# A change to a kernel

A Trainium2 kernel in raw Bass. Each change is traced through the code before it is run; then its result is given, and at the end why.

## The inputs

From the reference program:

~~~python
kernel_name = 'mk_decoder_preln_d1_seqx_r8_5c9738'
~~~

The reference program's inputs, by name, type and shape:

~~~text
x: float32 [4, 512, 128]
ctx_1024: float32 [4, 77, 128]
L0_attn_Wu: float32 [256, 128]
L0_attn_bu: float32 [256]
L0_attn_Wv: float32 [256, 128]
L0_attn_bv: float32 [256]
L0_attn_Wo: float32 [128, 256]
L0_attn_bo: float32 [128]
L0_attn_zero: float32 [8, 1]
L0_attn_pos: float32 [8, 255]
L0_xattn_Wq: float32 [128, 16, 64]
L0_xattn_Wk: float32 [128, 16, 64]
L0_xattn_Wv: float32 [128, 16, 64]
L0_xattn_Wo: float32 [16, 64, 128]
L0_xattn_proj: float32 [128, 64]
L0_ffn_router_w: float32 [8, 128]
L0_ffn_w_gate: float32 [8, 256, 128]
L0_ffn_w_up: float32 [8, 256, 128]
L0_ffn_w_down: float32 [8, 128, 256]
~~~

## The kernel

This version passes the check below. Parts that the changes do not touch are left out, as marked.

~~~python
import concourse.bass as bass
from concourse import mybir
from contextlib import ExitStack
F32 = mybir.dt.float32
F32R = mybir.dt.float32r
BF16 = mybir.dt.bfloat16
I32 = mybir.dt.int32
U32 = mybir.dt.uint32
ALU = mybir.AluOpType
ACT = mybir.ActivationFunctionType
AX = mybir.AxisListType
P = 128
NB = 4
POS = 512
TPB = POS // P
TILES = NB * TPB
# ... lines 17 to 19 left out
H, DH, M = 16, 64, 128
HA = P + 2
G = 4
# ... lines 23 to 25 left out
E, HID = 8, 256
TOKENS = NB * POS
TOPK = 2
CAP = TOKENS
ROW = P + 2
# ... lines 31 to 33 left out
RING = 8
# ... lines 35 to 37 left out
EARLY = 2 * RING
# ... lines 39 to 45 left out
def decoder_kernel(nc, x, ctxT, wuv, bu, bv, woaT, bo, coef, wk, wv, wq, wo, projT, router, wgu, wd,
                   out, xs, ys):
    with ExitStack() as ctx:
        def sb(name, shape, dt=F32, stack=ctx):
            return stack.enter_context(nc.sbuf_tensor(name, shape, dt))
        def sem(name):
            return ctx.enter_context(nc.semaphore(name))
        X = sb("X", [P, TILES, P])
# ... lines 54 to 64 left out
        stats = sb("stats", [P, TILES, 6])
        moments = sb("moments", [P, TILES, 2])
        moments_b = sb("moments_b", [P, TPB, 2])
        rstd = sb("rstd", [P, TPB])
        l_diff = sb("l_diff", [P, TPB])
        var_eps = sb("var_eps", [P, TPB])
        p_mhalf = sb("p_mhalf", [P, TILES])
        iota_e = sb("iota_e", [P, E])
        tri = sb("tri", [P, E, E])
        before = sb("before", [P, P], BF16)
# ... lines 75 to 80 left out
        base = sb("base", [P, E])
# ... lines 82 to 84 left out
        with ExitStack() as first:
# ... lines 86 to 108 left out
            v_hist = sa("v_hist", [P, NB, 2, POS])
            u_sb = sa("u_sb", [P, 2, POS])
            ln1 = sa("ln1", [P, 9, TILES])
            p_half = sa("p_half", [P, TILES])
# ... lines 113 to 119 stand in the diff
        top_v = sb("top_v", [P, TPB, 8])
        top_i = sb("top_i", [P, TPB, 8], U32)
        top_f = sb("top_f", [P, TPB, TOPK])
        chosen = sb("chosen", [P, TPB, TOPK, E])
        taken = sb("taken", [P, TPB, E], BF16)
# ... lines 125 to 131 stand in the diff
        t_end = sb("t_end", [1, E])
        t_start = sb("t_start", [1, E])
        t_jump = sb("t_jump", [1, E])
        t_skip = sb("t_skip", [1, E])
# ... lines 136 to 140 left out
        xb = sb("xb", [P, XRING, ROW])
# ... lines 142 to 145 left out
        with ExitStack() as second:
# ... lines 147 to 150 left out
            rden = sc("rden", [P, 2, TPB])
        y_back = sb("y_back", [P, NB, TOPK, POS])
        bank = [ctx.enter_context(nc.psum_tensor(f"bank{i}", [P, POS], F32)) for i in range(2)]
        num = ctx.enter_context(nc.psum_tensor("num", [P, TPB, POS], F32))
        bank += [num[:, i, :] for i in range(4)]
        bank += [ctx.enter_context(nc.psum_tensor(f"bank{i}", [P, POS], F32)) for i in (6, 7)]
        bank = [b if i in (2, 3, 4, 5) else b[:, :] for i, b in enumerate(bank)]
        uv_bank, kv_bank, ks_bank, o_bank, t_bank = bank[0:2], bank[2:4], bank[4:6], bank[6], bank[7]
# ... lines 159 to 186 left out
        z_full, relu_done, q_done = map(sem, ("z_full", "relu_done", "q_done"))
        num_done, rden_done, att_done = sem("num_done"), sem("rden_done"), sem("att_done")
        tb_full = sem("tb_full")
        ln3_stats, ln3_moments, ln3_step, y3_done, y3T_done, y3_twice = map(
            sem, ("ln3_stats", "ln3_moments", "ln3_step", "y3_done", "y3T_done", "y3_twice"))
        logits_full, silu_w_done, rank_full = sem("logits_full"), sem("silu_w_done"), sem("rank_full")
        route = sem("route")
        dest_done, sent = sem("dest_done"), sem("sent")
        table_step = sem("table_step")
        ld_xb = [sem(f"ld_xb{j}") for j in range(XRING)]
        tx_full, xT_done = sem("tx_full"), sem("xT_done")
        gu_full, silu_done, hid_done = sem("gu_full"), sem("silu_done"), sem("hid_done")
        dn_full, yo_done = sem("dn_full"), sem("yo_done")
        y_sent = [sem(f"y_sent{j}") for j in range(XRING)]
        ld_y = [sem(f"ld_y{n}") for n in range(NB)]
# ... lines 202 to 214 left out
        def batch(t, n):
            return t[:, n, :] if isinstance(n, int) else t[:, bass.ds(n, 1), :].rearrange("p a c -> p (a c)")
        def tile_of(n, t):
            return X[:, TPB * n + t, :] if isinstance(n, int) else \
                X[:, bass.ds(n * TPB + t, 1), :].rearrange("p a c -> p (a c)")
        xs_blocks = xs.rearrange("(a p) c -> p a c", p=P)
# ... lines 221 to 223 left out
        FILL_ROWS = xs_blocks.shape[1]
        CONSTS = 18 + RING
        WARM = 6
        FIRST = 3
# ... lines 228 to 240 stand in the diff
        FILLS = 3 * 16
        ROWS_EARLY, WORDS_EARLY, USED, ROWS_LATE, WORDS_LATE = 11, 14, 19, 32, 35
        LN1_STEPS = 10
        gu_bank, tx_bank, dn_bank = bank[0:2], bank[2:4], bank[4:6]
        def turned_x(s, j):
            return (t_bank, o_bank)[s][:, 0:P] if s < 2 else tx_bank[j % 2][:, 0:P]
        def wait_past(eng, semaphore, value):
            if not isinstance(value, int) or value > 0:
                eng.wait_ge(semaphore, value)
# ... lines 250 to 254 left out
        def wait_alone(eng, semaphore, value):
            eng.wait_ge(semaphore, value)
            if not isinstance(value, int):
                eng.sem_inc(waits_passed, 1)
# ... lines 259 to 279 left out
        def _(sp):
            for g in range(NG):
                part = slice(G // 2 * g, G // 2 * (g + 1))
                sp.dma_start(wk_sb[:, part, :], wk[:, part, :]).then_inc(ld_wk[g], 16)
            for i in range(2):
                part = slice(G * i, G * (i + 1))
                sp.dma_start(wv_sb[:, part, :], wv[:, part, :]).then_inc(ld_wvo[i], 16)
                sp.dma_start(wo_sb[0:DH, part, 0:P], wo[0:DH, part, :]).then_inc(ld_wvo[i], 16)
                sp.dma_start(wo_sb[DH:P, part, P:2 * P], wo[DH:P, part, :]).then_inc(ld_wvo[i], 16)
            sp.dma_start(wuv_sb[:, :], wuv).then_inc(ld_wuv, 16)
            sp.dma_start(X[:, TPB:2 * TPB, :], x_view[1, :, :, :]).then_inc(ld_x[1], 16)
            for dst, src in ((bias_v[:, :], bv), (bias_u[:, :], bu)):
                sp.dma_start(dst, src).then_inc(ld_bias, 16)
            sp.dma_start(wq_sb[:, :, :], wq).then_inc(ld_wq, 16)
            for n in range(2, NB):
                sp.dma_start(X[:, TPB * n:TPB * (n + 1), :], x_view[n, :, :, :]).then_inc(ld_x[n], 16)
            for dst, src in ((coef_sb[:, :, :], coef), (router_sb[:, :], router)):
                sp.dma_start(dst, src).then_inc(ld_small, 16)
            sp.dma_start(bias_o[:, :], bo).then_inc(ld_biaso, 16)
            sp.dma_start(woa_sb[:, :, :], woaT).then_inc(ld_woa, 16)
            sp.wait_ge(consts, CONSTS)
            for a in range(0, FILL_ROWS, 43):
                sp.dma_start(xs_blocks[:, a:a + 43, :],
                             pad_row[:, :].unsqueeze(1).broadcast_to([P, 43, ROW])).then_inc(filled, 16)
            sp.wait_ge(wq_lo_done, NG)
            sp.wait_ge(o_full, NB)
            sp.wait_ge(ks_free, UNITS * NB)
            sp.dma_start(wd_sb[:, :, :], wd).then_inc(ld_wd, 16)
            rows_at = {}
            wgu_rows = wgu.rearrange("e p c -> (e p c)").rearrange("(r c) -> r c", r=E * CAP)
            def read_rows(first, last):
                for s in range(first, last):
                    rows_at[s] = sp.value_load(table[0:1, s:s + 1]).with_bounds(min_val=0, max_val=PAD_ROW)
            def load_rows(s):
                if s >= XRING:
                    sp.wait_ge(y_sent[s % XRING], s // XRING * 16)
                sp.dma_start(xb[:, s % XRING, :], xs[bass.ds(rows_at[s], P), :]).then_inc(ld_xb[s % XRING], 16)
            def load_weights(s):
                if s >= WRING:
                    sp.wait_ge(gu_full, s - WRING + 1)
                at = (rows_at[s] & ((E - 1) * CAP)).with_bounds(min_val=0, max_val=(E - 1) * CAP)
                sp.dma_start(wgu_sb[:, s % WRING, :], wgu_rows[bass.ds(at, CAP), :].rearrange("(p a) c -> p (a c)", p=P)
                             ).then_inc(ld_wgu[s % WRING], 16)
            sp.wait_ge(table_step, ROWS_EARLY)
            read_rows(0, AHEAD)
            for s in range(FIRST):
                load_weights(s)
            read_rows(AHEAD, WRING)
            sp.wait_ge(sent, 16 * TOPK * TPB * (NB - 1))
            for s in range(FIRST - 1):
                load_rows(s)
            for s in range(FIRST, WRING):
                load_weights(s)
                load_rows(s - 1)
            load_rows(WRING - 1)
            for s in range(WRING, EARLY):
                if s % AHEAD == 0:
                    read_rows(s, s + AHEAD)
                load_rows(s)
                load_weights(s)
            sp.wait_ge(table_step, ROWS_LATE)
            read_rows(EARLY, EARLY + XRING)
            for s in range(EARLY, EARLY + 2):
                load_weights(s)
            sp.wait_ge(sent, 16 * TOPK * TPB * NB)
            for s in range(EARLY, EARLY + 2):
                load_rows(s)
            for s in range(EARLY + 2, RUN):
                if s >= EARLY + XRING:
                    read_rows(s, s + 1)
                load_weights(s)
                load_rows(s)
            for j in (*range(RUN % XRING, XRING), *range(RUN % XRING)):
                sp.wait_ge(y_sent[j], len(range(j, RUN, XRING)) * 16)
            for n in range(NB):
                sp.dma_start(y_back[:, n, :, :].rearrange("p k c -> p (k c)"), ys_view[n, :, :]).then_inc(ld_y[n], 16)
            for n in range(NB):
                sp.wait_ge(add_step, 2 * (n + 1))
                sp.dma_start(out_view[n, :, :, :], X[:, TPB * n:TPB * (n + 1), :]).then_inc(stored, 16)
            sp.wait_ge(stored, 16 * NB)
        @block.gpsimd
        def _(pool):
# ... lines 362 to 378 left out
            const(g.affine_select(out=ident[:, :], in_=ident[:, :], compare_op=ALU.not_equal, fill=1.0,
                                  base=0, pattern=[[-1, P]], channel_multiplier=1))
            const(g.memset(vw[:, :, :, P:P + 1], 1.0))
            const(g.iota(pad_row[:, P:P + 1].bitcast(I32), [[1, 1]], base=NO_DEST, channel_multiplier=0))
            const(g.affine_select(out=tri[:, :, :], in_=tri[:, :, :], compare_op=ALU.is_ge, fill=0.0,
                                  base=0, pattern=[[1, E], [-1, E]], channel_multiplier=0))
            const(g.affine_select(out=before[:, :], in_=before[:, :], compare_op=ALU.is_gt, fill=0.0,
                                  base=0, pattern=[[1, P]], channel_multiplier=-1))
# ... lines 387 to 395 left out
            def ln1_chain(tiles, before):
                mean, var = moments[:, tiles, 0], moments[:, tiles, 1]
                steps = [
# ... lines 399 to 410 left out
                for i, step in enumerate(steps):
                    pool.wait_ge(ln1_step, before + i)
                    step().then_inc(ln1_step, 1)
# ... lines 414 to 417 left out
            def ln_rstd(var_ap, step_sem, count):
                g.tensor_scalar(var_eps[:, :], var_ap, LN_EPS, None, ALU.add).then_inc(step_sem, 1)
                pool.wait_ge(step_sem, count + 1)
                g.tensor_tensor(rstd[:, :], var_eps[:, :], p_mhalf[:, 0:TPB], ALU.pow).then_inc(step_sem, 1)
# ... lines 422 to 424 left out
            def shortcut(n):
                pool.wait_ge(ln1_step, LN1_STEPS * (n + 1) + 2)
                pool.wait_ge(xn_done, TPB * (n + 1))
                for i in range(TPB * n, TPB * (n + 1)):
                    g.tensor_scalar(X[:, i, :], X[:, i, :], ln1[:, ONE_RSTD, i:i + 1], ln1[:, SHIFT, i:i + 1],
                                    ALU.mult, ALU.add).then_inc(shortcut_done, 1)
# ... lines 431 to 433 left out
                g.tensor_tensor(X[:, TPB * n:TPB * (n + 1), :], X[:, TPB * n:TPB * (n + 1), :],
                                bias_o[:, :].unsqueeze(1).broadcast_to([P, TPB, P]), ALU.add).then_inc(biased, 1)
# ... lines 436 to 441 left out
                if n + 2 < NB:
                    scales(n + 2)
            pool.wait_ge(filled, FILLS)
# ... lines 445 to 455 stand in the diff
            def scatter(m, t):
                if t == 0:
                    pool.wait_ge(dest_done, m + 1)
                    pool.sem_inc(waits_passed, 1)
                    wait_alone(pool, y3_twice, m + 1)
# ... lines 461 to 468 stand in the diff
                        ln2(NB - 1)
                    if m is not None and k == POOL_NORM:
                        third_norm(m)
                    for t in range(TPB):
                        if m is not None and k == SCATTER[t]:
                            scatter(m, t)
            def last_routing():
                third_norm(NB - 1)
            over_batches(pool, attention, last_routing)
            def send(s, j, turn):
                wait_alone(pool, yo_done, s + 1)
                g.indirect_dma_start(
                    out=ys, out_offset=bass.IndirectOffsetOnAxis(ap=xb[:, s % XRING, P:P + 1].bitcast(I32), axis=0),
                    in_=yo[:, s % XRING, :], in_offset=None, bounds_check=NO_DEST - 1, oob_is_err=False).then_inc(y_sent[s % XRING], 16)
            pipeline(pool, [(2, send)], beside={5: [lambda t=t: scatter(NB - 1, t) for t in range(TPB)]})
        @block.scalar
        def _(act):
# ... lines 486 to 488 left out
            act.dma_start(X[:, 0:TPB, :], x_view[0, :, :, :]).then_inc(ld_x[0], 16)
            act.dma_start(ctxT_sb[:, :], ctxT).then_inc(ld_ctx, 16)
            a.preload_act_table(ACT.Silu)
            def copy(dst, src, **kw):
                return a.activation(dst, src, ACT.Copy, **kw)
            for g in range(NG):
                act.wait_ge(wk_full, g + 1)
                copy(key_hi[:, POS * g:POS * (g + 1)], fold_bank[g], scale=RATIO).then_inc(wk_hi_done, 1)
            act.wait_ge(ld_ctx, 16)
            copy(ctxT_hi[:, :], ctxT_sb[:, :]).then_inc(ctx_hi_done, 1)
            for g in range(NG):
                act.wait_ge(wvo_full, g + 1)
                copy(wvo_hi[:, POS * g:POS * (g + 1)], fold_bank[g]).then_inc(wvo_hi_done, 1)
            act.wait_ge(consts, CONSTS)
            def y2T_high(n):
                act.wait_ge(t_full, t_job("y2", n) + 1)
                copy(y2T_hi[:, n, :], t_bank).then_inc(y2T_hi_done, 1)
            def wq_high(g):
                act.wait_ge(wq_full, g + 1)
                copy(feat_hi[:, POS * g:POS * (g + 1)], uv_bank[0], scale=RATIO).then_inc(wq_hi_done, 1)
            for n in range(NB):
                def values(i):
# ... lines 511 to 514 left out
                    copy(vw[:, i % 2, :, 0:P], kv_bank[1][0:CTX, :].rearrange("p (h d) -> p h d", h=G)).then_inc(vw_done, 1)
                def keep_kvw(u):
                    act.wait_ge(ks_full, UNITS * n + u + 1)
                    copy(kvw_sb[:, n, 2 * HA * u:2 * HA * (u + 1)], ks_bank[u % 2][:, 0:2 * HA]).then_inc(ks_free, 1)
# ... lines 519 to 522 left out
                copy(xnT[:, :], t_bank).then_inc(t_free, 1)
# ... lines 524 to 546 left out
            act.wait_ge(wq_lo_done, NG)
            def turned_rows(m):
                act.wait_ge(tb_full, m + 1)
# ... lines 550 to 556 stand in the diff
            def attention(n, m):
                for k in range(H):
                    f = n * H + k
                    act.wait_ge(z_full, f + 1)
                    wait_past(act, q_done, f - 1)
                    a.activation(relu_z[:, k % 2, :], z_bank[k % 2], ACT.Relu).then_inc(relu_done, 1)
                    wait_past(act, num_done, (f - 3) * TPB)
                    act.wait_ge(relu_done, f + 1)
                    if f == 0:
                        act.wait_ge(o_prod, NB)
# ... lines 567 to 577 stand in the diff
                copy(xT[:, j % 2, :], turned_x(s, j)).then_inc(xT_done, 1)
            def gate(s, j, turn):
                act.wait_ge(gu_full, s + 1)
# ... lines 581 to 585 left out
            pipeline(act, [(0, keep_x), (1, gate), (2, weigh)], beside={
                3: [lambda: turned_rows(NB - 1)],
                4: [lambda: second_rows(NB - 1)],
                5: [lambda: second_silu(NB - 1)]})
        @block.vector
        def _(dve):
# ... lines 592 to 594 left out
            def first_moments(n):
                dve.wait_ge(ld_x[n], 16)
                for t in range(TPB * n, TPB * (n + 1)):
                    v.bn_stats(stats[:, t, :], X[:, t, :]).then_inc(stats_done, 1)
                dve.wait_ge(stats_done, TPB * (n + 1))
                for t in range(TPB * n, TPB * (n + 1)):
                    v.bn_aggr(moments[:, t, :], stats[:, t, :]).then_inc(moments_done, 1)
            def wk_low(g):
                dve.wait_ge(wk_hi_done, g + 1)
                part = slice(POS * g, POS * (g + 1))
                lo(key_lo[:, part], fold_bank[g], key_hi[:, part], RATIO).then_inc(wk_lo_done, 1)
            def wvo_low(g):
                dve.wait_ge(wvo_hi_done, g + 1)
                part = slice(POS * g, POS * (g + 1))
                lo(wvo_lo[:, part], fold_bank[g], wvo_hi[:, part]).then_inc(wvo_lo_done, 1)
# ... lines 610 to 621 left out
            def first_norm(n):
# ... lines 623 to 625 left out
                for t in range(TPB * n, TPB * (n + 1)):
                    v.tensor_scalar(xn[:, t % TPB, :], X[:, t, :], moments[:, t, 0:1], ln1[:, SCALE, t:t + 1],
                                    ALU.subtract, ALU.mult).then_inc(xn_done, 1)
            first_norm(0)
            steps = [0]
# ... lines 631 to 633 left out
            def residual(n):
                dve.wait_ge(o_full, n + 1)
                dve.wait_ge(biased, n + 1)
                part = X[:, TPB * n:TPB * (n + 1), :].rearrange("p t c -> p (t c)")
                v.tensor_tensor(part, part, o_bank, ALU.add).then_inc(o_free, 1)
                dve.wait_ge(o_free, n + 1)
                for t in range(TPB):
                    v.bn_stats(stats[:, t, :], X[:, TPB * n + t, :]).then_inc(ln2_stats, 1)
                dve.wait_ge(ln2_stats, TPB * (n + 1))
                for t in range(TPB):
                    v.bn_aggr(moments_b[:, t, :], stats[:, t, :]).then_inc(ln2_moments, 1)
            def second_norm(n):
                dve.wait_ge(ln2_step, 2 * (n + 1))
                for t in range(TPB):
                    v.tensor_scalar(y2[:, t, :], X[:, TPB * n + t, :], moments_b[:, t, 0:1], rstd[:, t:t + 1],
                                    ALU.subtract, ALU.mult).then_inc(y2_done, 1)
            def y2T_low(n):
                dve.wait_ge(y2T_hi_done, n + 1)
                lo(y2T_lo[:, n, :], t_bank, y2T_hi[:, n, :]).then_inc(t_free, 1)
            def wq_low(g):
                dve.wait_ge(wq_hi_done, g + 1)
                part = slice(POS * g, POS * (g + 1))
                lo(feat_lo[:, part], uv_bank[0], feat_hi[:, part], RATIO).then_inc(wq_lo_done, 1)
            def keys(n, i):
# ... lines 658 to 661 left out
                v.tensor_scalar(kp[:, i % 2, :], kv_bank[0][0:CTX, :], 0.0, RELU_EPS, ALU.max, ALU.add).then_inc(kp_done, 1)
# ... lines 663 to 665 left out
            for n in range(NB):
                def convolve(m):
                    for j in range(2):
                        if m == n:
                            conv(v.tensor_scalar(acc[:, n % 2, j, :], v_hist[:, 0, j, :], coef_sb[:, j, m:m + 1], None, ALU.mult))
                        else:
                            dve.wait_ge(conv_step, steps[0] - 1)
# ... lines 673 to 706 left out
                dve.wait_ge(conv_step, steps[0])
                v.tensor_tensor(acc[:, n % 2, :, :], acc[:, n % 2, :, :], u_sb[:, :, :], ALU.mult).then_inc(o_prod, 1)
            v.memset(l_diff[:, :], 0.0).then_inc(route, 1)
            def over(ap, dim, shape):
                return ap.unsqueeze(dim).broadcast_to(shape)
            logits = o_bank[:, 0:TPB * E].rearrange("p (t e) -> p t e", e=E)
            rank = o_bank[:, 64:64 + TPB * E].rearrange("p (t e) -> p t e", e=E)
            total = o_bank[:, 128:128 + E]
            tcount = [0]
            def table_steps(first, count, start, stop):
                for make, wait in blocks_table(first, count)[start:stop]:
                    if wait and tcount[0]:
                        dve.wait_ge(table_step, tcount[0])
                    tcount[0] += 1
                    make().then_inc(table_step, 1)
            o = slice(0, 1)
            def blocks_table(first, count):
                steps = []
                def tstep(make, wait=True):
                    steps.append((make, wait))
                early = first == 0
                sh = [1, count, E]
                ge = t_ge[o, :, 0:count, :]
                index = seq[o, 0:count]
                tstep(lambda: v.scalar_tensor_tensor(t_cnt[o, :], base[o, :], 0.0 if early else float(P - 1), cap_e[o, :],
# ... lines 732 to 756 left out
                tstep(lambda: v.tensor_reduce(t_sum[o, 1, 0:count // RING],
                                              t_sum[o, 0, 0:count].rearrange("p (a b) -> p a b", b=RING), AX.X, ALU.add))
                tstep(lambda: v.tensor_copy(word_of[o, words], t_sum[o, 1, 0:count // RING]))
                assert len(steps) == (WORDS_EARLY if early else WORDS_LATE - USED)
                if early:
                    tstep(lambda: v.tensor_tensor(t_start[o, :], t_end[o, :], t_nb[o, :], ALU.subtract), False)
                    tstep(lambda: v.tensor_scalar(t_tmp[o, :], t_end[o, :], float(EARLY), None, ALU.min), False)
                    tstep(lambda: v.scalar_tensor_tensor(t_used[o, 0:E], t_start[o, :], float(EARLY), t_tmp[o, :], ALU.min, ALU.subtract))
                    tstep(lambda: v.tensor_tensor(t_skip[o, :], t_used[o, 0:E], t_used[o, 1:E + 1], ALU.subtract))
                    tstep(lambda: v.tensor_scalar(t_first[o, :], t_used[o, 0:1], -float(P), None, ALU.mult), False)
                    assert len(steps) == USED
                return steps
            def denominators(f):
# ... lines 770 to 872 stand in the diff
                9: [lambda: table_steps(EARLY, LATE, 13, 16)]})
            for n in range(NB):
                dve.wait_ge(ld_y[n], 16)
                part = X[:, TPB * n:TPB * (n + 1), :].rearrange("p t c -> p (t c)")
                for k in range(TOPK):
                    v.tensor_tensor(part, part, y_back[:, n, k, :], ALU.add).then_inc(add_step, 1)
# ... lines 879 to 881 left out
        def _(pe):
            def transposes(dst, srcs):
                for i, src in enumerate(srcs):
                    last = nc.tensor.transpose(dst[:, P * i:P * (i + 1)], src, ident[:, :])
                return last
# ... lines 887 to 910 left out
            def mixer_out(n):
# ... lines 912 to 916 left out
                for t in range(TPB):
                    part = slice(P * t, P * (t + 1))
# ... lines 919 to 922 left out
            def y2_back(n):
                pe.wait_ge(y2_done, TPB * (n + 1))
                turn("y2", n)
                transposes(t_bank, [y2[:, t, :] for t in range(TPB)]).then_inc(t_full, 1)
            for n in range(NB):
                c_hi, c_lo = (c[:, CTX * n:CTX * (n + 1)] for c in (ctxT_hi, ctxT_lo))
                def context(i):
                    f = NG * n + i
                    part = slice(POS * i, POS * (i + 1))
# ... lines 932 to 935 left out
                    split_matmul(kv_bank[0][0:CTX, :], c_hi, c_lo, key_hi[:, part], key_lo[:, part]).then_inc(kp_full, 1)
# ... lines 937 to 940 left out
                    split_matmul(kv_bank[1][0:CTX, :], c_hi, c_lo, wvo_hi[:, part], wvo_lo[:, part]).then_inc(vw_full, 1)
# ... lines 942 to 959 left out
                transposes(t_bank, [xn[:, t, :] for t in range(TPB)]).then_inc(t_full, 1)
# ... lines 961 to 993 left out
            def features(n, h):
                wait_past(pe, relu_done, n * H + h - 1)
                part = slice(M * h, M * (h + 1))
                split_matmul(z_bank[h % 2], feat_hi[:, part], feat_lo[:, part], batch(y2T_hi, n), batch(y2T_lo, n)
                             ).then_inc(z_full, 1)
            def numerators(n, h):
                f = n * H + h
                pe.wait_ge(q_done, f + 1)
                kvw_h = batch(kvw_sb[:, :, HA * h:HA * (h + 1)], n)
                for t in range(TPB):
                    part = slice(P * t, P * (t + 1))
                    if t % 2 == 0:
                        wait_past(pe, att_done, (f - 2) * TPB + t + 2)
                    nc.tensor.matmul(num[:, 2 * (h % 2) + t // 2, HA * (t % 2):HA * (t % 2 + 1)], q[:, h % 4, part], kvw_h,
# ... lines 1008 to 1014 stand in the diff
                for t in range(TPB):
                    last = nc.tensor.matmul(o_bank[:, E * t:E * (t + 1)], y3T[:, P * t:P * (t + 1)], router_sb[:, :],
                                            start=t == 0, stop=t == TPB - 1, skip_group_check=True)
                last.then_inc(logits_full, 1)
            def ranks(m):
                pe.wait_ge(route, m * ROUTE_STEPS + TAKEN_STEP + 1)
                nc.tensor.matmul(o_bank[:, 64:64 + TPB * E], before[:, :], taken[:, :, :].rearrange("p t e -> p (t e)"),
                                 start=True, stop=False, skip_group_check=True)
                for t in range(TPB):
                    if t + 1 < TPB:
                        nc.tensor.matmul(o_bank[:, 64 + E * (t + 1):64 + E * TPB].rearrange("p (a e) -> p a e", e=E), ones_bf[:, :],
                                         taken[:, t, :].unsqueeze(1).broadcast_to([P, TPB - 1 - t, E]),
# ... lines 1027 to 1029 left out
                last.then_inc(rank_full, 1)
            def attention(n, m):
                for k in range(H):
                    features(n, k)
                    if k >= LAG:
                        numerators(n, k - LAG)
                    elif m is not None:
                        numerators(m, k - LAG + H)
                    if m is None:
                        if k == PE_MIXER:
                            mixer_out(NB - 1)
                        if k == PE_Y2:
                            y2_back(NB - 1)
# ... lines 1043 to 1053 stand in the diff
                words[:] = [pe.value_load(word_of[0:1, bass.ds(w, 1)]) if not isinstance(w, int) or 0 <= w < BLOCKS // RING
                            else None for w in (i - 1, i)]
            def last_routing():
                for h in range(H - LAG, H):
                    if h == H - 1:
                        pe.wait_ge(table_step, WORDS_EARLY)
                        load_experts(0)
                    numerators(NB - 1, h)
            over_batches(pe, attention, last_routing)
            pe.wait_ge(ld_wd, 16)
            def turn_x(s, j, turn, offset):
                pe.wait_ge(ld_xb[s % XRING], s // XRING * 16 + 16)
                wait_past(pe, xT_done, s - 1)
                if s == 2:
                    pe.wait_ge(att_done, (NB * H - 1) * TPB)
                nc.tensor.transpose(turned_x(s, j), xb[:, s % XRING, 0:P], ident[:, :]).then_inc(tx_full, 1)
            def gate_up(s, j, turn, offset):
# ... lines 1071 to 1073 left out
                for c in range(2 * HID // P):
                    part = slice(P * c, P * (c + 1))
# ... lines 1076 to 1078 left out
            def down(s, j, turn, offset):
# ... lines 1080 to 1082 left out
                for c in range(2):
                    part = slice(P * c, P * (c + 1))
# ... lines 1085 to 1095 left out
            pipeline(pe, [(0, turn_x), (1, gate_up), (2, down)], next_experts, beside={
# ... lines 1097 to 1099 left out
                late=lambda: pe.wait_ge(table_step, WORDS_LATE))
# ... lines 1101 to 1135 left out
~~~

## The check

Each version is built for the chip and then run in the instruction-level simulator with its race detector on. The run must end, and the outputs must be finite and agree with the reference within bounds. A version can fail by a data race, a semaphore race, a deadlock, NaN or inf, wrong values, a read of memory that it has not written, or a refusal by the build. The simulator fills memory that was never written with NaN and refuses most reads of bytes that still belong to an earlier tile.

## Change 1, to the kernel above

~~~diff
--- before.py
+++ after.py
@@ -113,7 +113,7 @@
             p_mone = sa("p_mone", [P, TILES])
         V_EPS, RSTD, STD, RMS, INV, SCALE, ONE_RSTD, NEG_SHIFT, SHIFT = range(9)
         wd_sb = sb("wd_sb", [P, E, HID])
-        rows = sb("rows", [P, TOPK, TPB, ROW])
+        rows = sb("rows", [P, 2, TOPK, TPB, ROW])
         y3T = sb("y3T", [P, POS])
         l_inv = sb("l_inv", [P, TPB])
         l_silu = sb("l_silu", [P, TPB])
@@ -125,7 +125,7 @@
         slot_e = sb("slot_e", [P, TPB, E])
         slot_k = sb("slot_k", [P, TPB, TOPK, E])
         slot_f = sb("slot_f", [P, TPB, TOPK])
-        slot_i = sb("slot_i", [P, TPB, TOPK], I32)
+        slot_i = sb("slot_i", [P, 2, TPB, TOPK], I32)
         t_cnt = sb("t_cnt", [1, E], I32)
         t_nb = sb("t_nb", [1, E])
         t_prod = sb("t_prod", [1, E, E])
@@ -228,13 +228,10 @@
         PE_MIXER, PE_Y2, ACT_Y2, DVE_Y2, POOL_LN2 = 2, 6, 6, 3, 2
         POOL_NORM = 3
         SCATTER = (10, 11, 12, 13)
-        DVE_NORM = 0
         DVE_NEXT = 1
-        DVE_ROUTE = (3, 3, 3, 3, 3, 4, 4, 4)
-        DVE_TABLE = 5
-        ACT_Y3 = 5
-        ACT_SECOND = 8
-        PE_Y3, PE_LOGITS, PE_RANKS = 5, 6, 8
+        ACT_Y3, ACT_TWICE, ACT_SECOND = (5, 7), (5, 9), (8, 11)
+        PE_Y3, PE_LOGITS, PE_RANKS = (5, 7), (6, 8), (8, 11)
+        DVE_TABLE = (5, 2)
         ROUTE_STEPS = 21
         TAKEN_STEP, DIFF_STEP = 11, 13
         NEVER_ZERO = -1e-30
@@ -445,11 +442,11 @@
             def third_norm(m):
                 wait_alone(pool, ln3_moments, m * TPB + TPB)
                 g.tensor_scalar(var_eps[:, :], moments_b[:, :, 1], LN_EPS, None, ALU.add).then_inc(ln3_step, 1)
-                if not isinstance(m, int) or m > 0:
-                    wait_alone(pool, sent, m * 16 * TOPK * TPB)
+                if m > 1:
+                    wait_alone(pool, sent, (m - 1) * 16 * TOPK * TPB)
                 pool.wait_ge(ln3_step, m * 2 + 1)
                 g.tensor_tensor(rstd[:, :], var_eps[:, :], p_mhalf[:, 0:TPB], ALU.pow).then_inc(ln3_step, 1)
-                g.tensor_copy(rows[:, :, :, P].bitcast(I32),
+                g.tensor_copy(rows[:, m % 2, :, :, P].bitcast(I32),
                               batch4(dest, m).rearrange("p a k t -> p (a k) t")).then_inc(dest_done, 1)
             def batch4(t, m):
                 return t[:, m:m + 1, :, :] if isinstance(m, int) else t[:, bass.ds(m, 1), :, :]
@@ -461,8 +458,8 @@
                     wait_alone(pool, route, m * ROUTE_STEPS + ROUTE_STEPS + 1)
                 for k in range(TOPK):
                     g.indirect_dma_start(
-                        out=xs, out_offset=bass.IndirectOffsetOnAxis(ap=slot_i[:, t, k:k + 1], axis=0),
-                        in_=rows[:, k, t, :], in_offset=None).then_inc(sent, 16)
+                        out=xs, out_offset=bass.IndirectOffsetOnAxis(ap=slot_i[:, m % 2, t, k:k + 1], axis=0),
+                        in_=rows[:, m % 2, k, t, :], in_offset=None).then_inc(sent, 16)
             def attention(n, m):
                 for k in range(H):
                     if m is None and k == POOL_LN2:
@@ -550,7 +547,7 @@
                 copy(y3T[:, :], t_bank).then_inc(y3T_done, 1)
             def second_rows(m):
                 act.wait_ge(y3_done, m * TPB + TPB)
-                copy(rows[:, 1, :, 0:P], rows[:, 0, :, 0:P]).then_inc(y3_twice, 1)
+                copy(rows[:, m % 2, 1, :, 0:P], rows[:, m % 2, 0, :, 0:P]).then_inc(y3_twice, 1)
             def second_silu(m):
                 act.wait_ge(route, m * ROUTE_STEPS + DIFF_STEP + 1)
                 a.activation(l_silu[:, :], l_diff[:, :], ACT.Silu).then_inc(silu_w_done, 1)
@@ -567,11 +564,14 @@
                     copy(q[:, k % 4, :], relu_z[:, k % 2, :], bias=RELU_EPS).then_inc(q_done, 1)
                     if m is None and k == ACT_Y2:
                         y2T_high(NB - 1)
-                    if m is not None and k == ACT_Y3:
-                        turned_rows(m)
-                        second_rows(m)
-                    if m is not None and k == ACT_SECOND:
-                        second_silu(m)
+                    if m is not None:
+                        late = m < NB - 2
+                        if k == ACT_Y3[late]:
+                            turned_rows(m)
+                        if k == ACT_TWICE[late]:
+                            second_rows(m)
+                        if k == ACT_SECOND[late]:
+                            second_silu(m)
             over_batches(act, attention, lambda: None)
             def keep_x(s, j, turn):
                 act.wait_ge(tx_full, s + 1)
@@ -770,103 +770,190 @@
                 dve.wait_ge(num_done, f * TPB + TPB)
                 banks = num[:, 2 * (f % 2):2 * (f % 2) + 2, 0:2 * HA].rearrange("p b (t c) -> p b t c", t=2)
                 v.reciprocal(rden[:, f % 2, :].rearrange("p (b t) -> p b t", t=2), banks[:, :, :, P]).then_inc(rden_done, 1)
-            def weighted_sum(n, h):
+            def weighted_sum(n, h, t):
                 f = n * H + h
                 banks = num[:, 2 * (f % 2):2 * (f % 2) + 2, 0:2 * HA].rearrange("p b (t c) -> p b t c", t=2)
-                if f == 0:
-                    denominators(0)
-                dve.wait_ge(rden_done, f + 1)
-                for t in range(TPB):
-                    wait_past(dve, att_done, (f - 1) * TPB + t + 1)
-                    v.scalar_tensor_tensor(tile_of(n, t), banks[:, t // 2, t % 2, 0:P], rden[:, f % 2, t:t + 1], tile_of(n, t),
-                                           ALU.mult, ALU.add).then_inc(att_done, 1)
-                    if t == DVE_NEXT and f + 1 < NB * H:
-                        denominators(f + 1)
-            def third_moments(m):
-                wait_alone(dve, att_done, m * H * TPB + H * TPB)
-                for t in range(TPB):
-                    v.bn_stats(stats[:, t, :], tile_of(m, t)).then_inc(ln3_stats, 1)
+                if t == 0:
+                    if f == 0:
+                        denominators(0)
+                    dve.wait_ge(rden_done, f + 1)
+                wait_past(dve, att_done, (f - 1) * TPB + t + 1)
+                v.scalar_tensor_tensor(tile_of(n, t), banks[:, t // 2, t % 2, 0:P], rden[:, f % 2, t:t + 1], tile_of(n, t),
+                                       ALU.mult, ALU.add).then_inc(att_done, 1)
+                if t == DVE_NEXT and f + 1 < NB * H:
+                    denominators(f + 1)
+            def third_stats(m, t):
+                wait_alone(dve, att_done, (m + 1) * H * TPB)
+                v.bn_stats(stats[:, t, :], tile_of(m, t)).then_inc(ln3_stats, 1)
+            def third_moments(m, t):
                 wait_alone(dve, ln3_stats, m * TPB + TPB)
-                for t in range(TPB):
-                    v.bn_aggr(moments_b[:, t, :], stats[:, t, :]).then_inc(ln3_moments, 1)
-            def third_norm(m):
+                v.bn_aggr(moments_b[:, t, :], stats[:, t, :]).then_inc(ln3_moments, 1)
+            def third_norm(m, t):
                 dve.wait_ge(ln3_step, m * 2 + 2)
-                for t in range(TPB):
-                    v.tensor_scalar(rows[:, 0, t, 0:P], tile_of(m, t), moments_b[:, t, 0:1], rstd[:, t:t + 1],
-                                    ALU.subtract, ALU.mult).then_inc(y3_done, 1)
-            def routing(m):
-                count = [0]
-                def step(make, wait=True):
-                    if wait:
-                        wait_alone(dve, route, m * ROUTE_STEPS + count[0] + 1)
-                    count[0] += 1
-                    make().then_inc(route, 1)
-                kk, ke, e3 = [P, TPB, TOPK], [P, TPB, TOPK, E], [P, TPB, E]
-                def top():
-                    dve.wait_ge(logits_full, m + 1)
+                v.tensor_scalar(rows[:, m % 2, 0, t, 0:P], tile_of(m, t), moments_b[:, t, 0:1], rstd[:, t:t + 1],
+                                ALU.subtract, ALU.mult).then_inc(y3_done, 1)
+            kk, ke, e3 = [P, TPB, TOPK], [P, TPB, TOPK, E], [P, TPB, E]
+            def before_step(m, step):
+                wait_alone(dve, route, m * ROUTE_STEPS + step + 1)
+            def top(m, t):
+                dve.wait_ge(logits_full, m + 1)
+                v.max(top_v[:, t, :], logits[:, t, :]).then_inc(route, 1)
+            def top_index(m, t):
+                before_step(m, TPB)
+                v.max_index(top_i[:, t, :], top_v[:, t, :], logits[:, t, :]).then_inc(route, 1)
+            def top_number(m):
+                before_step(m, 8)
+                v.tensor_copy(top_f[:, :, :], top_i[:, :, 0:TOPK]).then_inc(route, 1)
+            def choose(m):
+                before_step(m, 9)
+                v.tensor_tensor(chosen[:, :, :, :], over(top_f[:, :, :], 3, ke),
+                                iota_e[:, :].unsqueeze(1).unsqueeze(1).broadcast_to(ke), ALU.is_equal).then_inc(route, 1)
+            def take(m):
+                before_step(m, 10)
+                v.tensor_tensor(taken[:, :, :], chosen[:, :, 0, :], chosen[:, :, 1, :], ALU.add).then_inc(route, 1)
+            def difference(m):
+                v.tensor_tensor(l_diff[:, :], top_v[:, :, 1], top_v[:, :, 0], ALU.subtract).then_inc(route, 1)
+            def never_zero(m):
+                before_step(m, 12)
+                v.tensor_scalar(l_diff[:, :], l_diff[:, :], NEVER_ZERO, None, ALU.min).then_inc(route, 1)
+            def inverse(m):
+                before_step(m, 13)
+                v.reciprocal(l_inv[:, :], l_diff[:, :]).then_inc(route, 1)
+            def slots(m):
+                dve.wait_ge(rank_full, m + 1)
+                v.tensor_tensor(slot_e[:, :, :], rank, over(base[:, :], 1, e3), ALU.add).then_inc(route, 1)
+            def slots_chosen(m):
+                before_step(m, 15)
+                v.tensor_tensor(slot_k[:, :, :, :], chosen[:, :, :, :], over(slot_e[:, :, :], 2, ke), ALU.mult).then_inc(route, 1)
+            def places(m):
+                before_step(m, 16)
+                v.tensor_reduce(slot_f[:, :, :], slot_k[:, :, :, :], AX.X, ALU.add).then_inc(route, 1)
+            def second_weight(m):
+                dve.wait_ge(silu_w_done, m + 1)
+                v.tensor_tensor(rows[:, m % 2, 1, :, P + 1], l_silu[:, :], l_inv[:, :], ALU.mult).then_inc(route, 1)
+            def counts(m):
+                v.tensor_tensor(base[:, :], base[:, :], total, ALU.add).then_inc(route, 1)
+            def first_weight(m):
+                before_step(m, 18)
+                v.tensor_scalar(rows[:, m % 2, 0, :, P + 1], rows[:, m % 2, 1, :, P + 1], -1.0, 1.0, ALU.mult, ALU.add).then_inc(route, 1)
+            def place_numbers(m):
+                before_step(m, 17)
+                v.tensor_copy(slot_i[:, m % 2, :, :], slot_f[:, :, :]).then_inc(route, 1)
+            def beside_late(m, k, t):
+                if k == 0:
+                    third_stats(m, t)
+                if k == 1 and t < 2:
+                    third_moments(m, 2 * t)
+                    third_moments(m, 2 * t + 1)
+                if k == 2:
+                    third_norm(m, t)
+                if k == 5 and t >= 2:
+                    top(m, 2 * t - 4)
+                    top(m, 2 * t - 3)
+                if k == 6 and t < 2:
+                    top_index(m, 2 * t)
+                    top_index(m, 2 * t + 1)
+                if (k, t) == (6, 2):
+                    top_number(m)
+                if (k, t) == (6, 3):
+                    choose(m)
+                if (k, t) == (7, 0):
+                    take(m)
+                if (k, t) == (7, 1):
+                    difference(m)
+                if (k, t) == (7, 2):
+                    never_zero(m)
+                if (k, t) == (7, 3):
+                    inverse(m)
+                if (k, t) == (9, 0):
+                    slots(m)
+                if (k, t) == (9, 1):
+                    slots_chosen(m)
+                if (k, t) == (9, 2):
+                    places(m)
+                if (k, t) == (9, 3):
+                    second_weight(m)
+                    counts(m)
+                if (k, t) == (10, 0):
+                    first_weight(m)
+                    place_numbers(m)
+            def beside_last(m, k, t):
+                if (k, t) == (0, TPB - 1):
+                    for i in range(TPB):
+                        third_norm(m, i)
+                if (k, t) == (3, 3):
+                    for i in range(TPB):
+                        top(m, i)
+                    for i in range(TPB):
+                        top_index(m, i)
+                    top_number(m)
+                if (k, t) == (4, 0):
+                    choose(m)
+                if (k, t) == (4, 1):
+                    take(m)
+                    difference(m)
+                if (k, t) == (4, 2):
+                    never_zero(m)
+                if (k, t) == (4, 3):
+                    inverse(m)
+                    slots(m)
+                    slots_chosen(m)
+                if (k, t) == (5, 0):
+                    places(m)
+                    second_weight(m)
+                    counts(m)
+                if (k, t) == (5, 1):
+                    first_weight(m)
+                    place_numbers(m)
+                if (k, t) >= DVE_TABLE:
+                    i = TPB * (k - DVE_TABLE[0]) + t - DVE_TABLE[1]
+                    table_steps(0, EARLY, min(i, WORDS_EARLY), min(i + 1, WORDS_EARLY))
+            def attention(n, m):
+                if n == NB - 1:
                     for t in range(TPB):
-                        step(lambda: v.max(top_v[:, t, :], logits[:, t, :]), False)
-                def top_index():
+                        third_stats(m, t)
                     for t in range(TPB):
-                        step(lambda: v.max_index(top_i[:, t, :], top_v[:, t, :], logits[:, t, :]), t == 0)
-                def choose():
-                    step(lambda: v.tensor_copy(top_f[:, :, :], top_i[:, :, 0:TOPK]))
-                    step(lambda: v.tensor_tensor(chosen[:, :, :, :], over(top_f[:, :, :], 3, ke),
-                                                 iota_e[:, :].unsqueeze(1).unsqueeze(1).broadcast_to(ke), ALU.is_equal))
-                def take():
-                    step(lambda: v.tensor_tensor(taken[:, :, :], chosen[:, :, 0, :], chosen[:, :, 1, :], ALU.add))
-                def difference():
-                    step(lambda: v.tensor_tensor(l_diff[:, :], top_v[:, :, 1], top_v[:, :, 0], ALU.subtract), False)
-                    step(lambda: v.tensor_scalar(l_diff[:, :], l_diff[:, :], NEVER_ZERO, None, ALU.min))
-                def slots():
-                    dve.wait_ge(rank_full, m + 1)
-                    step(lambda: v.tensor_tensor(slot_e[:, :, :], rank, over(base[:, :], 1, e3), ALU.add), False)
-                    step(lambda: v.tensor_tensor(slot_k[:, :, :, :], chosen[:, :, :, :], over(slot_e[:, :, :], 2, ke), ALU.mult))
-                def places():
-                    step(lambda: v.tensor_reduce(slot_f[:, :, :], slot_k[:, :, :, :], AX.X, ALU.add))
-                    step(lambda: v.tensor_tensor(base[:, :], base[:, :], total, ALU.add), False)
-                    step(lambda: v.tensor_copy(slot_i[:, :, :], slot_f[:, :, :]))
-                def weights():
-                    weight = rows[:, :, :, P + 1]
-                    step(lambda: v.reciprocal(l_inv[:, :], l_diff[:, :]), False)
-                    dve.wait_ge(silu_w_done, m + 1)
-                    step(lambda: v.tensor_tensor(weight[:, 1, :], l_silu[:, :], l_inv[:, :], ALU.mult))
-                    step(lambda: v.tensor_scalar(weight[:, 0, :], weight[:, 1, :], -1.0, 1.0, ALU.mult, ALU.add))
-                    assert count[0] == ROUTE_STEPS, count[0]
-                return [top, top_index, choose, take, difference, slots, places, weights]
-            def attention(n, m):
-                if m is not None:
-                    third_moments(m)
-                    steps = list(zip(DVE_ROUTE, routing(m), strict=True))
+                        third_moments(m, t)
                 for k in range(H):
                     if m is None and k == 0:
                         residual(NB - 1)
-                    weighted_sum(n, k)
+                    for t in range(TPB):
+                        weighted_sum(n, k, t)
+                        if m is not None and n < NB - 1:
+                            beside_late(m, k, t)
+                        if n == NB - 1:
+                            beside_last(m, k, t)
                     if m is None and k == 0:
                         second_norm(NB - 1)
                     if m is None and k == DVE_Y2:
                         y2T_low(NB - 1)
-                    if m is not None:
-                        if k == DVE_NORM:
-                            third_norm(m)
-                        for at, step in steps:
-                            if at == k:
-                                step()
-                        if n == NB - 1 and k >= DVE_TABLE:
-                            i = 3 * (k - DVE_TABLE)
-                            table_steps(0, EARLY, min(i, WORDS_EARLY), min(i + 3, WORDS_EARLY))
             def last_routing():
-                third_moments(NB - 1)
+                for t in range(TPB):
+                    third_stats(NB - 1, t)
+                for t in range(TPB):
+                    third_moments(NB - 1, t)
             over_batches(dve, attention, last_routing)
             def hidden(s, j, turn):
                 dve.wait_ge(silu_done, s + 1)
                 v.tensor_tensor(hid[:, j % 2, :], gu_bank[j % 2][:, HID:2 * HID], silu_g[:, j % 2, :], ALU.mult).then_inc(hid_done, 1)
-            part = routing(NB - 1)
+            def last_norm():
+                for t in range(TPB):
+                    third_norm(NB - 1, t)
+            def last_choice():
+                for t in range(TPB):
+                    top(NB - 1, t)
+                for t in range(TPB):
+                    top_index(NB - 1, t)
+                for step in (top_number, choose, take, difference, never_zero, inverse):
+                    step(NB - 1)
+            def last_places():
+                for step in (slots, slots_chosen, places, second_weight, counts, first_weight, place_numbers):
+                    step(NB - 1)
             pipeline(dve, [(1, hidden)], beside={
-                2: [lambda: third_norm(NB - 1)],
+                2: [last_norm],
                 3: [lambda: table_steps(0, EARLY, WORDS_EARLY, USED)],
-                4: part[0:5],
-                5: part[5:8],
+                4: [last_choice],
+                5: [last_places],
                 6: [lambda: table_steps(EARLY, LATE, 0, 4)],
                 7: [lambda: table_steps(EARLY, LATE, 4, 9)],
                 8: [lambda: table_steps(EARLY, LATE, 9, 13)],
@@ -1008,7 +1095,7 @@
                                      start=True, stop=True).then_inc(num_done, 1)
             def turn_rows(m):
                 pe.wait_ge(y3_done, m * TPB + TPB)
-                transposes(t_bank, [rows[:, 0, t, 0:P] for t in range(TPB)]).then_inc(tb_full, 1)
+                transposes(t_bank, [rows[:, m % 2, 0, t, 0:P] for t in range(TPB)]).then_inc(tb_full, 1)
             def router_logits(m):
                 pe.wait_ge(y3T_done, m + 1)
                 pe.wait_ge(route, m * ROUTE_STEPS + 1)
@@ -1043,11 +1130,12 @@
                         if k == H - 1:
                             pe.wait_ge(t_free, 2 * NB)
                     else:
-                        if k == PE_Y3:
+                        late = m < NB - 2
+                        if k == PE_Y3[late]:
                             turn_rows(m)
-                        if k == PE_LOGITS:
+                        if k == PE_LOGITS[late]:
                             router_logits(m)
-                        if k == PE_RANKS:
+                        if k == PE_RANKS[late]:
                             ranks(m)
             words = []
             def load_experts(i):
~~~

### Trace

1. The hunks, in order.
 - `rows` and `slot_i` gain a slot dimension of 2, indexed by `m % 2`.
 - The constants change: `ACT_*` and `PE_*` become pairs indexed by `late`, and `DVE_TABLE` becomes `(5, 2)`.
 - Pool `third_norm`: the wait on `sent` becomes `(m - 1) * 16 * TOPK * TPB`, only for `m > 1`. The copy of `dest` goes to slot `m % 2`.
 - `scatter` and `second_rows` index the slot.
 - ACT and PE place `turned_rows`, `second_rows`, `second_silu`, `turn_rows`, `router_logits` and `ranks` at new k.
 - DVE: `weighted_sum` runs per t, and routing is split into single functions placed by `beside_late` (m = 0, 1) and `beside_last` (m = 2). The order of the `route` increments changes.
 - The last routing becomes three lists in the pipeline.

2. Space. `rows` grows by 2·4·130·4 = 4160 bytes and `slot_i` by 32 bytes per partition. The total cannot be formed because many allocations are left out, so space stays open at low weight.

3. `route` counts for one m, with base value B = 21m + 1. Four `top` give B+4, four `top_index` B+8, `top_number` B+9, `choose` B+10, `take` B+11. PE `ranks` waits for `m * 21 + 12`, which is B+11 and matches. `difference` gives B+12 and `never_zero` B+13; `second_silu` waits for 21m+14 = B+13, which matches. Then come `inverse` B+14, `slots` B+15, `slots_chosen` B+16, `places` B+17, `second_weight` B+18, `counts` B+19, `first_weight` B+20 and `place_numbers` B+21. That is 21 increments, and `scatter` waits for 21m+22, as needed.

4. Is each read inside routing covered? `before_step(m, s)` waits for B+s. `top_index` waits B+4, `take` B+10, `inverse` B+13, `slots_chosen` B+15, `places` B+16. `second_weight` reads `l_inv`, complete at B+14 and covered by the wait for B+16. `first_weight` waits B+18, exactly `second_weight`. `place_numbers` waits B+17, exactly `places`. No wait within the batch covers `counts` (B+19); this is followed in step 8.

5. Can the new placement deadlock? In the late form, `top` first runs after `weighted_sum(n, 5, 2)`, with 23 sums of the batch issued. `router_logits` is at PE k = 8, behind `numerators(n, 8 - LAG)`. `LAG` is left out; with 2, head 6 needs at most (6-2)·4+4 = 20 sums, which 23 covers. `slots` after (9, 0) has 37 issued; `ranks` at k = 11 needs 7·4+4 = 32. `second_weight` at (9, 3) needs `second_silu` at ACT k = 11, whose `num_done` wait needs head 7, also reachable. For m = 2, `top` at (3, 3) has 16 issued against 12, and `slots` at (4, 3) has 20 against 20. No cycle appears with LAG of 2 or 3.

6. Are `stats` and `moments_b` reused safely? `third_stats` waits `att_done >= (m+1)*64`, the last sum of batch m. `third_moments` waits for all four stats. Batch m+1 overwrites `moments_b` only after DVE waited on `logits_full` of batch m, which follows `y3T_done`, `tb_full` and `y3_done`, so the readers are complete. `taken` is guarded by `rank_full`, and `l_diff` and `l_silu` by `silu_w_done` and `route`. These are closed.

7. Does the `sent` wait protect slot `m % 2`? Pool's program order is `third_norm(0)`, eight scatters of batch 0, `third_norm(1)`, eight scatters of batch 1, `third_norm(2)`. At m = 1 `if m > 1:` skips the wait, and `scatter` contains waits on `dest_done`, `y3_twice` and `route` only; its lines are all printed. Nothing therefore requires batch 0's DMAs to have landed before batch 1's are issued.
 At m = 2 the wait is for (2-1)·16·2·4 = 128, while 16 DMAs, worth 256, may be in flight on this one semaphore. The before version waited for 256, everything issued, so no other increments could satisfy it. Now 128 can be made up partly from batch 1's engine increments while a DMA of batch 0 is short of its 16. The Trainium skill's page "DMA: Bandwidth & Descriptors" states that two DMAs in flight sharing one semaphore can let a wait pass early, and that each slot in flight needs its own semaphore.
 The next Pool instructions are the `pow` and the `tensor_copy` into `rows[:, 0, :, :, P]`, bytes that batch 0's scatters read. DVE's `third_norm` and `place_numbers` rely on the same wait for `rows` and `slot_i[:, 0]`. At m = 3 the wait is for 256 against 384 issued, with the same weakness. No other printed wait by Pool or DVE orders batch 0's sends before these writes; SP's wait for 384 is on another engine and later. The suspicion stands as a semaphore race, with a data race behind it.

8. `base` into the early table. `counts(2)` is issued at (5, 0) and writes `base`. At (5, 1) `first_weight` waits B+18 and `place_numbers` B+17, both below B+19. At (5, 2) `weighted_sum` waits `att_done` for the sum four back, (4, 2), issued before `counts`. Then table step 0 reads `base[o, :]`; its guard is `if wait and tcount[0]`, and `tcount[0]` is 0, so it does not wait. The removed code had `slot_i` waiting after the `base` add, which covered this read. The page "VectorE: DVE Perf Modes" says the drain does not make a same-engine read-after-write safe, though an intervening instruction removed the measured staleness. A race detector that goes by semaphores would have no edge here. This is a second fault, a data race, reached at head 5 of n = 3.

9. Remaining places. ACT `second_rows(m)` waits for `y3_done` and writes the same slot's second half, and `scatter` waits `y3_twice`. PE `turn_rows` reads slot `m % 2` after `y3_done`. SP's wait for 384 comes before any send that leads to batch 3's scatters in the pipeline. In the pipeline, `last_places` is followed by late table steps reading `base`; whether a wait covers `counts(3)` depends on `pipeline` lines that are left out.

10. Weighing. Two faults stand. The `sent` wait of `third_norm(2)` comes early in the n = 3 pass, before the table reads `base` at (5, 2). It is a wait that increments of two batches can meet, whatever completion order one run happens to show. The unwaited `base` read is the nearest rival and would appear as a data race. The forecast is failure, first as a semaphore race on `sent`.

Verdict before the run: it fails with a semaphore race (chance of passing: 10 in 100).

### Result

The version failed with a semaphore race.

~~~text
SemaphoreRace: Pool (I-950) waits for semaphore $186 sent >= 128, which can be met by Pool (I-892) (incremented it to 16), Pool (I-895) (incremented it to 32), Pool (I-898) (incremented it to 48), Pool (I-901) (incremented it to 64), Pool (I-904) (incremented it to 80), Pool (I-907) (incremented it to 96), Pool (I-910) (incremented it to 112), Pool (I-913) (incremented it to 128) and also by Pool (I-925) (incremented it to 144), Pool (I-928) (incremented it to 160), Pool (I-931) (incremented it to 176), Pool (I-934) (incremented it to 192), Pool (I-937) (incremented it to 208), Pool (I-940) (incremented it to 224), Pool (I-943) (incremented it to 240), Pool (I-946) (incremented it to 256): on hardware the wait may pass after either.
~~~

## Trying a fix

Step 7 found it: Pool's `sent >= 128` is the wait of `third_norm(2)`, I-892 to I-913 are batch 0's scatters and I-925 to I-946 batch 1's. Each slot needs its own count. Step 8's unwaited `base` reads are mended too, through `place_numbers`.

~~~diff
--- before.py
+++ after.py
@@ -192,5 +192,5 @@
         logits_full, silu_w_done, rank_full = sem("logits_full"), sem("silu_w_done"), sem("rank_full")
         route = sem("route")
-        dest_done, sent = sem("dest_done"), sem("sent")
+        dest_done, sent = sem("dest_done"), [sem(f"sent{i}") for i in range(2)]
         table_step = sem("table_step")
         ld_xb = [sem(f"ld_xb{j}") for j in range(XRING)]
@@ -323,5 +323,6 @@
                 load_weights(s)
             read_rows(AHEAD, WRING)
-            sp.wait_ge(sent, 16 * TOPK * TPB * (NB - 1))
+            for i in range(2):
+                sp.wait_ge(sent[i], 16 * TOPK * TPB * ((NB - i) // 2))
             for s in range(FIRST - 1):
                 load_rows(s)
@@ -339,5 +340,6 @@
             for s in range(EARLY, EARLY + 2):
                 load_weights(s)
-            sp.wait_ge(sent, 16 * TOPK * TPB * NB)
+            for i in range(2):
+                sp.wait_ge(sent[i], 16 * TOPK * TPB * (NB // 2))
             for s in range(EARLY, EARLY + 2):
                 load_rows(s)
@@ -444,5 +446,5 @@
                 g.tensor_scalar(var_eps[:, :], moments_b[:, :, 1], LN_EPS, None, ALU.add).then_inc(ln3_step, 1)
                 if m > 1:
-                    wait_alone(pool, sent, (m - 1) * 16 * TOPK * TPB)
+                    wait_alone(pool, sent[m % 2], m // 2 * 16 * TOPK * TPB)
                 pool.wait_ge(ln3_step, m * 2 + 1)
                 g.tensor_tensor(rstd[:, :], var_eps[:, :], p_mhalf[:, 0:TPB], ALU.pow).then_inc(ln3_step, 1)
@@ -460,5 +462,5 @@
                     g.indirect_dma_start(
                         out=xs, out_offset=bass.IndirectOffsetOnAxis(ap=slot_i[:, m % 2, t, k:k + 1], axis=0),
-                        in_=rows[:, m % 2, k, t, :], in_offset=None).then_inc(sent, 16)
+                        in_=rows[:, m % 2, k, t, :], in_offset=None).then_inc(sent[m % 2], 16)
             def attention(n, m):
                 for k in range(H):
@@ -838,5 +840,5 @@
                 v.tensor_scalar(rows[:, m % 2, 0, :, P + 1], rows[:, m % 2, 1, :, P + 1], -1.0, 1.0, ALU.mult, ALU.add).then_inc(route, 1)
             def place_numbers(m):
-                before_step(m, 17)
+                before_step(m, 19)
                 v.tensor_copy(slot_i[:, m % 2, :, :], slot_f[:, :, :]).then_inc(route, 1)
             def beside_late(m, k, t):
~~~

Batches 2 and 3 send only after Pool has waited for all 128 of their own slot, so no later increment can stand in for a counted one. SP waits for 256 and 128, then 256 and 256. `place_numbers` now waits for `counts`, issued earlier, which orders both table reads of `base` without a cycle. One more semaphore is needed; a left-out use of `sent`, or a race hidden among the moved steps, is the remaining risk. Chance of passing: 80 in 100.

The patched version passed the check.

The pass confirms that a count per slot closes the race on `sent`: the patch cures it and keeps both slots of `rows` and `slot_i`. The patched version was not run on a chip. The `base` hunk was not tested alone, so its need is unproven; it gives up only the freedom of `place_numbers` to start before `counts` ends. That it also orders the late table reads rests on left-out `pipeline` lines.

## Why change 1 failed

The deciding rule is on the Trainium skill's page "DMA: Bandwidth & Descriptors": DMAs in flight that share a semaphore can meet an earlier wait through partial engine completions. Where a wait counts the increments of DMAs, as here, an increment that it did not count is safe only if it is ordered after the wait or after the increments that were counted. Before the change, `m * 16 * TOPK * TPB` asked for everything that Pool had issued, so nothing uncounted was in flight, and the single slot was free once it passed.

On a chip the early pass would let Pool and DVE overwrite `rows` and `slot_i` of slot 0 while a scatter may still read `rows` or use its indices. The page supports that hazard; how often it would strike, given a whole batch between the two groups, is not run.

The trace in hindsight. Step 7 decided it: its count of the increments in flight, the wait skipped by `if m > 1:` and the shared semaphore all hold. Step 5 rested on a guessed `LAG`, step 9 on the left-out `pipeline`, and step 2 left the space total open; the pass of the patched version settles space and deadlock for that version. Step 8's second fault, the unwaited `base` read, was shown by no message. The patched version has `place_numbers` wait on `route` for 2·21 + 1 + 19 = 62, the completion of `counts(2)`, ahead of that read. No run has that wait left out and the `sent` race cured, so whether the check would have reported the read stays open.

To carry over. When a buffer gains a second slot and the wait that frees it is relaxed by one batch, count the DMA increments that can have been issued on that semaphore by the time the wait passes. If they exceed the awaited value, and nothing orders the extra ones after the wait or after the awaited ones, the wait can pass early. A semaphore per slot closes this and keeps the overlap; waiting for everything issued closes it too, but gives the overlap up.
